# A change to a kernel

A Trainium2 kernel in raw Bass. Each change is traced through the code before it is run; then its result is given, and at the end why.

## The inputs

From the reference program:

~~~python
kernel_name = 'mk_conv_seq_d2_conv_nchw96_r4_490bd8'
~~~

The reference program's inputs, by name, type and shape:

~~~text
x: float32 [4, 24, 64, 64]
L0_conv_rpb_table: float32 [225, 3]
L0_conv_qkv_w: float32 [72, 24]
L0_conv_qkv_b: float32 [72]
L0_conv_proj_w: float32 [24, 24]
L0_conv_proj_b: float32 [24]
L0_conv_norm1_g: float32 [24]
L0_conv_norm1_b: float32 [24]
L0_conv_norm2_g: float32 [24]
L0_conv_norm2_b: float32 [24]
L0_conv_pin_w: float32 [126, 24]
L0_conv_dw_w: float32 [126, 1, 3, 3]
L0_conv_pout_w: float32 [24, 63]
L1_conv_w1: float32 [24, 24]
L1_conv_b1: float32 [24]
L1_conv_g1: float32 [24]
L1_conv_be1: float32 [24]
L1_conv_m1: float32 [24]
L1_conv_v1: float32 [24]
L1_conv_wg: float32 [48, 48]
L1_conv_bg: float32 [48]
L1_conv_gg: float32 [48]
L1_conv_beg: float32 [48]
L1_conv_mg: float32 [48]
L1_conv_vg: float32 [48]
L1_conv_w2: float32 [24, 48]
L1_conv_b2: float32 [24]
L1_conv_g2: float32 [24]
L1_conv_be2: float32 [24]
L1_conv_m2: float32 [24]
L1_conv_v2: float32 [24]
L1_conv_wf1: float32 [96, 24]
L1_conv_bf1: float32 [96]
L1_conv_wf2: float32 [24, 96]
L1_conv_bf2: float32 [24]
~~~

## The kernel

This version passes the check below. Parts that the changes do not touch are left out, as marked.

~~~python
from contextlib import ExitStack
import concourse.bass as bass
from concourse import mybir
F32 = mybir.dt.float32
F32R = mybir.dt.float32r
ALU = mybir.AluOpType
ACT = mybir.ActivationFunctionType
AX = mybir.AxisListType
B, C, H, W = 4, 24, 64, 64
NT = H * W
WS, SHIFT = 8, 4
NH, HD = 3, 8
HID = 63
# ... lines 14 to 16 left out
CH = 512
NCH = NT // CH
WT = WS * WS
NREG = 4
KX = BC + 1 + NREG
TOK = CH // 128
GR = TOK * 4
SPLIT = C // 2
# ... lines 25 to 41 left out
PACK_W = _at
PACK_LOADS = (0, PACK_AT["rpb"], PACK_AT["wproj"], PACK_W)
(V_N1G, V_N1B, V_B1, V_G1, V_BE1, V_M1, V_V1, V_B2, V_G2, V_BE2, V_M2, V_V2, V_BF2, V_BNEPS) = range(14)
PAD = 128
VW = 2 * HD + 2
RING = 4
def build(nc, xw, xt, feat, pack, out):
    scratch = nc.dram_tensor("scratch", [B, PAD + C * NT + PAD], F32, kind="Internal").ap()
    with ExitStack() as ctx:
        def sb(stack, name, shape, dt=F32):
            return stack.enter_context(nc.sbuf_tensor(name, shape, dt))
        def sem(name):
            return ctx.enter_context(nc.semaphore(name))
        psum = ctx.enter_context(nc.psum_tensor("psum", [128, 8 * 512], F32))
        def bank(n, cols=512):
            return psum[:, 512 * n:512 * n + cols]
        pk = sb(ctx, "pk", [128, PACK_W])
# ... lines 59 to 66 left out
        var = sb(ctx, "var", [128, 2, GR])
        rstd = sb(ctx, "rstd", [128, 2, GR])
# ... lines 69 to 76 left out
        mx = sb(ctx, "mx", [128, 2, 2, 2 * NH])
        def wt(name, c0=0, c1=None):
            r, c = PACK[name]
            a = PACK_AT[name]
            return pk[0:r, a + c0:a + (c if c1 is None else c1)]
        def vec(n):
            return wt("vecs", n, n + 1)
        wca, wcb = wt("pina"), wt("pinb")
# ... lines 85 to 87 left out
        kmv = sb(att, "kmv", [128, 2, 2, WS, NH, WT])
        stq = sb(att, "stq", [128, 2, 2, WS, 128])
        xtok = sb(att, "xtok", [128, RING, GR * C])
        cen = sb(att, "cen", [128, 2, GR, C])
        xhat = sb(att, "xhat", [128, TOK, BC])
        xs = sb(att, "xs", [KX, 2, CH])
        val = sb(att, "val", [128, 2, TOK, 2, 2, NH, VW])
        diff = sb(att, "diff", [128, 2, 2 * NH, 2, WT])
# ... lines 96 to 128 left out
                    (sta2[:, :], stb2[:, :]), (sta[:, 0, :], stb[:, 0, :]))[b][n]
        stacked = [sta[0:BC, 1, :], stb[0:BC, 1, :]]
        x_in = [sem(f"x_in{n}") for n in range(RING)]
        channels_in = [sem(f"channels_in{n}") for n in range(RING)]
        rows_in, first_in, rpb_in, weights_in = (sem(n) for n in ("rows_in", "first_in", "rpb_in", "weights_in"))
# ... lines 134 to 139 stand in the diff
            xs_ready = (sem(n) for n in ("sum_ready", "mean_ready", "cen_ready", "sqr_ready", "ssq_ready", "var_ready",
                                         "rstd_ready", "xhat_ready", "xs_turned", "xs_ready"))
        x1_turned, sum2_ready, cen2_ready, sqr2_ready, ssq2_ready, var2_ready, rstd2_ready = (
            sem(n) for n in ("x1_turned", "sum2_ready", "cen2_ready", "sqr2_ready", "ssq2_ready", "var2_ready",
                             "rstd2_ready"))
        root_ready = sem("root_ready")
        gained_ready, norm2_ready, y_ready = sem("gained_ready"), sem("norm2_ready"), sem("y_ready")
        y_stored = [sem(f"y_stored{par}") for par in range(2)]
        x1_stored = [sem(f"x1_stored{par}") for par in range(2)]
        q_made, k_made, stq_ready, kmv_ready = (sem(n) for n in ("q_made", "k_made", "stq_ready", "kmv_ready"))
        v_made, val_ready = sem("v_made"), sem("val_ready")
        scores_made, max_ready, diff_ready, turned, probs_ready, mixed = (
            sem(n) for n in ("scores_made", "max_ready", "diff_ready", "turned", "probs_ready", "mixed"))
        rz_ready, ot_ready, out_turned, mt_ready, projected, x1s_ready = (
            sem(n) for n in ("rz_ready", "ot_ready", "out_turned", "mt_ready", "projected", "x1s_ready"))
        bordered, edged = ([sem(f"{name}{n}") for n in range(2)] for name in ("bordered", "edged"))
        pads_in, stack_in = sem("pads_in"), [[sem(f"stack_in{n}{b}") for b in range(B)] for n in range(2)]
        conv_made, gelu_ready, gated_ready = sem("conv_made"), sem("gelu_ready"), sem("gated_ready")
        pout_made, x2_ready, w1_made, h_ready = sem("pout_made"), sem("x2_ready"), sem("w1_made"), sem("h_ready")
        h_doubled = sem("h_doubled")
        gg_ready, gf_full, gf_high = sem("gg_ready"), sem("gf_full"), sem("gf_high")
        weights_high, x3_sum, x3_high = sem("weights_high"), sem("x3_sum"), sem("x3_high")
        weights_split = sem("weights_split")
        hpart_ready, hmin_ready = sem("hpart_ready"), sem("hmin_ready")
        near_ready, xj_ready, wg_made = sem("near_ready"), sem("xj_ready"), sem("wg_made")
        gf_low = [sem(f"gf_low{p}") for p in range(2)]
        w2_made, x3_ready, wf1_made, wf2_made, yo_ready = (
            sem(n) for n in ("w2_made", "x3_ready", "wf1_made", "wf2_made", "yo_ready"))
# ... lines 168 to 174 stand in the diff
            if isinstance(count, int) and count <= 0:
                return
            eng.wait_ge(s, count)
        def chunk(buf, n):
            return buf[:, bass.ts(n, CH)]
        def own_rows(p):
            return slice(64 * p, 64 * p + 64)
        def other_rows(p):
            return slice(64 * (1 - p), 64 * (1 - p) + 64)
        def identity_of(p, par):
            rows = other_rows(p)
            dst = stq[rows, par, p].rearrange("k w (j q) -> k (w j) q", q=WT)
            return dst, wt("eye", rows.start, rows.stop)[rows].unsqueeze(1).to_broadcast([64, 2 * WS, WT])
        def positions_of(p, par):
# ... lines 189 to 198 stand in the diff
            return 16 * (4 if par else 5) * (b + 1)
        def store_y(queue, m):
            b, i = divmod(m, 2)
            queue.wait_ge(y_ready, m + 1)
            tokens = scratch[b, PAD:PAD + C * NT].rearrange("(t c) -> t c", c=C)
            def rows_of(row, groups):
                part = tokens[W * row:W * (row + 8 * groups)]
                return part.rearrange("(g p k) c -> p g (k c)", g=groups, k=TOK)
# ... lines 207 to 215 left out
        def load_stack(queue, b, n):
            c0, c1 = STACKS[n]
            for y in range(3):
                src = scratch[b]
                off = PAD + (y - 1) * W - 1 + c0 * NT
                src = bass.AP(src.tensor, src.offset + off, [[NT, c1 - c0], [1, 3], [1, NT]])
                at = 3 * SPLIT * y
                queue.dma_start(stack(n, b)[at:at + 3 * SPLIT], src).then_inc(stack_in[n][b], 16)
        block = ctx.enter_context(nc.Block())
        @block.sync
        def _(sp):
            p0, p1, p2, p3 = PACK_LOADS
            def load_tokens(m):
                if m >= RING:
                    sp.wait_ge(cen_ready, m - RING + 1)
                sp.dma_start(xtok[:, m % RING], xt[:, GR * C * m:GR * C * (m + 1)]).then_inc(x_in[m % RING], 16)
            def load_channels(m):
                if m >= RING:
                    sp.wait_ge(x1s_ready, m - RING + 1)
                sp.dma_start(xin[:, m % RING], chunk(xw, m)).then_inc(channels_in[m % RING], 16)
            def store_x1(m):
                b, i = divmod(m, 2)
                sp.wait_ge(x1s_ready, m + 1)
                for g in range(4):
                    src, r0 = x1s[C * g:C * g + C, i], 32 * i + 8 * g - SHIFT
                    dst = x1[C * b:C * b + C]
                    if r0 < 0:
                        sp.dma_start(dst[:, H - SHIFT:H], src[:, 0:SHIFT]).then_inc(x1_stored[i], 16)
                        sp.dma_start(dst[:, 0:8 - SHIFT], src[:, SHIFT:8]).then_inc(x1_stored[i], 16)
                    else:
                        sp.dma_start(dst[:, r0:r0 + 8], src).then_inc(x1_stored[i], 16)
            def wait_for_y(b):
                for par in range(2):
                    sp.wait_ge(y_stored[par], y_count(par, b))
# ... lines 250 to 257 stand in the diff
            for m in range(RING):
                load_channels(m)
            sp.dma_start(bass.AP(scratch.tensor, 0, [[2 * PAD + C * NT, B], [PAD + C * NT, 2], [1, PAD]]),
                         feat[1:2, 0:2 * B * PAD].rearrange("o (b e n) -> (o b) e n", b=B, e=2))\
                .then_inc(pads_in, 16)
            for m in range(NCH):
                if m + RING < NCH:
                    load_tokens(m + RING)
                if m >= 3:
                    store_y(sp, m - 3)
# ... lines 268 to 271 left out
                if m in (4, 6):
                    if m == 4:
                        sp.wait_ge(pads_in, 16)
                    b = m // 2 - 2
                    wait_for_y(b)
                    load_stack(sp, b, 0)
                    load_stack(sp, b, 1)
            store_y(sp, 5)
            store_x1(6)
            wait_for_y(2)
            sp.wait_ge(scores_made, WS * NCH)
            load_stack(sp, 2, 0)
            load_stack(sp, 2, 1)
            store_x1(7)
            wait_for_y(3)
            sp.wait_ge(conv_made, NCH)
            load_stack(sp, 3, 0)
            load_stack(sp, 3, 1)
            out_rows = out.rearrange("b c h w -> (b c) (h w)")
            def place_xj(c):
                sp.wait_ge(xj_ready, c + 1)
                for p in range(2):
                    own, other = slice(G2 * p, G2 * p + G2), slice(G2 * (1 - p), G2 * (1 - p) + G2)
                    sp.dma_start(chunk(stacked[p], c)[other], xj[own, c % 2, :]).then_inc(xj_in[c % 2], 16)
            for c in (1, 2, 3):
                place_xj(c)
            for c in range(NCH):
                if c + 4 < NCH:
                    place_xj(c + 4)
                sp.wait_ge(yo_ready, c + 1)
                sp.dma_start(out_rows[:, c * CH:(c + 1) * CH], yo[:, c % 2, :]).then_inc(stored[c % 2], 16)
            for par in range(2):
                sp.wait_ge(stored[par], 16 * (NCH // 2))
# ... lines 305 to 310 stand in the diff
            blocks = val.rearrange("k a t p j h c -> k (a t p j h) c")
            for w in range(2):
                l = g.memset(blocks[64 * w:64 * w + 64, :, 2 * HD + w:2 * HD + w + 1], 1.0)
            l.then_inc(value_ones, 1)
            pool.wait_ge(first_in, 16)
            pool.wait_ge(queries_zeroed, 1)
            pool.wait_ge(value_ones, 1)
            for p in range(2):
                g.tensor_copy(*identity_of(p, 0))
            pool.wait_ge(rpb_in, 16)
            g.tensor_copy(*positions_of(1, 0)).then_inc(consts_ready, 1)
            pool.wait_ge(consts_ready, 1)
            g.memset(stq[:, 1], 0.0).then_inc(queries_zeroed, 1)
            g.memset(power[:], -0.5)
            g.memset(mt[:], 1.0).then_inc(filled, 1)
            def centre(m):
                pool.wait_ge(sum_ready, m + 1)
                g.tensor_scalar(mean[:, :], sums[:, 0, :], 1.0 / C, None, ALU.mult).then_inc(mean_ready, 1)
                pool.wait_ge(mean_ready, m - 1)
                g.tensor_tensor(cen[:, m % 2], xtok[:, m % RING].rearrange("p (g c) -> p g c", c=C),
                                mean[:, :].unsqueeze(2).to_broadcast([128, GR, C]), ALU.subtract).then_inc(cen_ready, 1)
            def first_norm(m):
                pool.wait_ge(var_ready, m + 1)
                pool.wait_ge(xhat_ready, m)
                g.tensor_tensor(rstd[:, 0, :], var[:, 0, :], power[:, :], ALU.pow).then_inc(rstd_ready, 1)
                pool.wait_ge(rstd_ready, m + 1)
                pool.wait_ge(xs_turned, m)
                g.tensor_tensor(xhat[:, :, :].rearrange("p k (r c) -> p (k r) c", c=C), cen[:, m % 2],
                                rstd[:, 0, :].unsqueeze(2).to_broadcast([128, GR, C]), ALU.mult).then_inc(xhat_ready, 1)
            def second_norm(m):
                b, par = divmod(m, 2)
                pool.wait_ge(cen2_ready, m + 1)
                g.tensor_tensor(gained[:, :, :], cen2[:, par],
                                wt("gain2").unsqueeze(1).to_broadcast([128, GR, C]), ALU.mult)\
                    .then_inc(gained_ready, 1)
                pool.wait_ge(var2_ready, m + 1)
                g.tensor_tensor(rstd[:, 1, :], var[:, 1, :], power[:, :], ALU.pow).then_inc(rstd2_ready, 1)
# ... lines 348 to 350 left out
                g.tensor_tensor(cen2[:, par], gained[:, :, :],
                                rstd[:, 1, :].unsqueeze(2).to_broadcast([128, GR, C]), ALU.mult).then_inc(norm2_ready, 1)
                pool.wait_ge(norm2_ready, m + 1)
                if b:
                    pool.wait_ge(y_stored[par], y_count(par, b - 1))
                g.tensor_tensor(ytok[:, par].rearrange("p g (k c) -> p k g c", c=C),
                                cen2[:, par].rearrange("p (k g) c -> p k g c", g=4),
                                wt("shift2").unsqueeze(1).unsqueeze(1).to_broadcast([128, TOK, 4, C]), ALU.add)\
                    .then_inc(y_ready, 1)
            def edges(b):
                for n in range(2):
                    image = stack(n, b).rearrange("k (h w) -> k h w", w=W)
                    pool.wait_ge(stack_in[n][b], 48)
                    def mask(part, side):
                        return g.tensor_scalar(part, part, wt("edge", side, side + 1), None, ALU.mult)
                    mask(image[:, 0, :], 2)
                    mask(image[:, H - 1, :], 3).then_inc(bordered[n], 1)
                    pool.wait_ge(bordered[n], b + 1)
# ... lines 369 to 389 stand in the diff
                    edges(0)
            edges(1)
            second_norm(6)
            second_norm(7)
            edges(2)
            edges(3)
            def low_f(c):
                pool.wait_ge(gf_high, 3 * c + 3)
                g.tensor_tensor(gfr[:, c % 2, 2, 1, :], gf[:, c % 2, 2, :], gfr[:, c % 2, 2, 0, :].bitcast(F32),
                                ALU.subtract).then_inc(gf_low[1], 1)
            for c in range(NCH):
                low_f(c)
# ... lines 402 to 418 stand in the diff
                l.then_inc(v_made, 1)
            def turn_xhat(m, at=6):
                pe.wait_ge(xhat_ready, m + 1)
                for k in range(TOK):
                    l = nc.tensor.transpose(bank(at)[0:BC, 128 * k:128 * k + 128], xhat[:, k, :], wt("eye"))
                l.then_inc(xs_turned, 1)
            def turn_x1(m):
                pe.wait_ge(x1s_ready, m + 1)
                rows = x1s[:, m % 2].rearrange("b r w -> b (r w)").rearrange("b (p k) -> b k p", k=TOK)
                for k in range(TOK):
                    l = nc.tensor.transpose(bank(6)[:, BC * k:BC * k + BC], rows[:, k, :],
                                            wt("eye", 0, BC)[0:BC])
# ... lines 431 to 442 stand in the diff
                    for p in range(2):
                        l = mm(s[:, NH * WT * p:NH * WT * (p + 1)], stq[:, m % 2, p, 2 * pair + w, :],
                               kmv[:, m % 2, p, 2 * pair + w].rearrange("k h n -> k (h n)"), start=True, stop=True)
                    l.then_inc(scores_made, 1)
            def turn(t):
                pe.wait_ge(diff_ready, t + 1)
                wait(pe, probs_ready, t)
                for k in range(2 * NH):
                    l = nc.tensor.transpose(psum[:, 1024 + 128 * k:1024 + 128 * k + 128],
                                            diff[:, t % 2, k].rearrange("p w n -> p (w n)"), wt("eye"))
                l.then_inc(turned, 1)
            def mix(m, l):
                t, half = 4 * m + l, l // 2
                if l == 0:
                    pe.wait_ge(val_ready, m + 1)
                if l % 2 == 0:
                    wait(pe, ot_ready, 2 * m + half - 1)
                pe.wait_ge(probs_ready, t + 1)
                o = bank(4 + half)
                for k in range(2 * NH):
                    p, h = divmod(k, NH)
                    at = 2 * VW * (6 * (l % 2) + k)
                    x = mm(o[:, at:at + 2 * VW], pt[:, t % 2, 128 * k:128 * k + 128], val[:, m % 2, l, p, :, h, :],
                           start=True, stop=True)
                x.then_inc(mixed, 1)
            def turn_out(m):
                pe.wait_ge(ot_ready, 2 * m + 2)
                for k in range(TOK):
                    l = nc.tensor.transpose(bank(7)[0:BC, 128 * k:128 * k + 128], ot[:, m % 2, BC * k:BC * k + BC],
                                            wt("eye"))
# ... lines 473 to 478 stand in the diff
                for l in range(4):
                    t = 4 * m + l
                    if not last or l < 3:
                        turn(t + 1)
                    if l < 2:
# ... lines 484 to 486 left out
                    if l == 0 and not last:
                        make_k(m + 1)
# ... lines 489 to 503 left out
                    else:
                        if l == 2 and m >= 1:
                            turn_out(m - 1)
                        if l == 2 and m + 2 < NCH:
# ... lines 508 to 511 left out
                            turn_xhat(m + 2)
                        if l == 3:
                            if m + 2 < NCH:
                                make_q(m + 2)
                            if m >= 1:
                                project(m - 1)
# ... lines 518 to 533 stand in the diff
                b, c = divmod(u, NCH)
                if c == 0:
                    pe.wait_ge(edged[0], b + 1)
                    pe.wait_ge(edged[1], b + 1)
                wait(pe, gated_ready, u - 3)
                mm(bank(u % 4), wca, chunk(stack(0, b), c), start=True, stop=False)
                mm(bank(u % 4), wcb, chunk(stack(1, b), c), start=False, stop=True).then_inc(conv_made, 1)
            def gated_out(n):
                pe.wait_ge(gated_ready, (B - 1) * NCH + n + 1)
                wait(pe, x2_ready, n - 1)
                for p in range(2):
                    l = mm(bank(4 + n % 2)[0:BC], wt("pout", BC * p, BC * p + BC), chunk(gated[:, p, :], n),
                           start=(p == 0), stop=(p == 1))
                l.then_inc(pout_made, 1)
            def first_product(n):
                pe.wait_ge(x2_ready, n + 1)
                wait(pe, h_doubled, n - 1)
                mm(bank(6 + n % 2)[0:BC], wt("w1"), chunk(x2, n), start=True, stop=True).then_inc(w1_made, 1)
# ... lines 552 to 571 left out
            def grapher_in_first():
                for p in range(2):
                    mm(bank(p)[0:BC], wt("wgh", BC * p, BC * p + BC), chunk(stacked[0], 0), start=True, stop=False)
                pe.wait_ge(xj_ready, 1)
                for p in range(2):
                    mm(bank(p)[0:BC], wt("wgx", BC * p, BC * p + BC), xj[:, 0, :], start=False, stop=True)\
                        .then_inc(wg_made, 1)
            def grapher_in(c):
                pe.wait_ge(xj_in[c % 2], 32 * ((c + 1) // 2))
                wait(pe, gg_ready, 2 * c)
                for p in range(2):
                    mm(bank(p)[0:BC], wt("wg", BC * p, BC * p + BC), chunk(stacked[p], c),
                       start=True, stop=True).then_inc(wg_made, 1)
            PARTS = ((0, 0), (1, 0), (0, 1))
            def grapher_out(c):
                wait(pe, x3_ready, c)
                for p in range(2):
                    pe.wait_ge(gg_ready, 2 * c + p + 1)
                    l = mm(bank(2)[0:BC], wt("w2", BC * p, BC * p + BC), gg[:, c % 2, p, :],
                           start=(p == 0), stop=(p == 1))
                l.then_inc(w2_made, 1)
            def mlp_in(c):
                pe.wait_ge(x3_ready, c + 1)
                wait(pe, gf_full, 3 * c)
                for f in range(3):
                    for n, (part, x_part) in enumerate(PARTS):
                        l = mm(bank(3 + f), wf1r[:, part, 128 * f:128 * f + 128], x3r[:, c % 2, x_part, :],
                               start=(n == 0), stop=(n == 2))
                    l.then_inc(wf1_made, 1)
            def mlp_out(c):
                wait(pe, yo_ready, c)
                for f in range(3):
# ... lines 604 to 607 left out
                    for n, (part, g_part) in enumerate(PARTS):
                        l = mm(bank(6)[0:BC], wf2r[:, part, BC * f:BC * f + BC], gfr[:, c % 2, f, g_part, :],
                               start=(f == 0 and n == 0), stop=(f == 2 and n == 2))
                l.then_inc(wf2_made, 1)
            for f in range(3):
                l = mm(bank(3)[:, f:f + 1], wt("wf1", 128 * f, 128 * f + 128), col(T2), start=True, stop=True)
# ... lines 614 to 630 left out
        def _(act):
            a = nc.scalar.activation
            def square(k, m):
                centred, consumed, done = ((cen_ready, ssq_ready, sqr_ready), (cen2_ready, ssq2_ready, sqr2_ready))[k]
                act.wait_ge(centred, m + 1)
                wait(act, consumed, m)
                a(sqr[:, k], (cen2 if k else cen)[:, m % 2], ACT.Square).then_inc(done, 1)
            def take_xs(m, at=6):
                act.wait_ge(xs_turned, m + 1)
                wait(act, v_made, m - 1)
# ... lines 641 to 659 stand in the diff
                    l = a(dst, src, ACT.Copy, scale=own)
                if p:
                    l.then_inc(kmv_ready, 1)
            def take_v(m, at=6):
                act.wait_ge(v_made, m + 1)
                wait(act, mixed, 4 * (m - 1))
                if m < 2:
                    act.wait_ge(value_ones, 1)
                for w in range(2):
                    rows = slice(64 * w, 64 * w + 64)
                    dst = val[rows, m % 2].rearrange("k t p j h c -> k (t p j h) c")[:, :, HD * w:HD * w + HD]
                    l = a(dst, bank(at)[rows, 0:TOK * BC].rearrange("k (x d) -> k x d", d=HD), ACT.Copy)
                l.then_inc(val_ready, 1)
            def take_out(m):
                act.wait_ge(out_turned, m + 1)
                wait(act, projected, m)
                if m == 0:
                    act.wait_ge(filled, 1)
                a(mt[0:BC, :], bank(7)[0:BC], ACT.Copy).then_inc(mt_ready, 1)
            def exps(t):
                act.wait_ge(turned, t + 1)
                wait(act, mixed, t - 1)
                a(pt[:, t % 2, :], psum[:, 1024:1024 + 768], ACT.Exp).then_inc(probs_ready, 1)
            def attend(m):
                last = m == NCH - 1
                for l in range(4):
                    if not last or l < 3:
                        exps(4 * m + l + 1)
# ... lines 688 to 692 left out
                    if l == 2 and m >= 2:
                        square(1, m - 2)
                    if l == (1 if last else 2) and m >= 1:
                        take_out(m - 1)
                    if l == 2 and m + 2 < NCH:
                        take_xs(m + 2)
                    if l == 3 and m + 3 < NCH:
# ... lines 700 to 724 stand in the diff
                act.wait_ge(w1_made, n + 1)
                for x, done in zip(stacked, (h_ready, h_doubled)):
                    a(chunk(x, n), bank(6 + n % 2)[0:BC], ACT.Identity, bias=col(T1), scale=col(S1)).then_inc(done, 1)
            def gelu_c(u):
                act.wait_ge(conv_made, u + 1)
                wait(act, gated_ready, u - 3)
                a(gel[:, u % 4, :], bank(u % 4)[0:64], ACT.Gelu).then_inc(gelu_ready, 1)
            act.wait_ge(folded, 1)
            square(1, 6)
# ... lines 734 to 736 left out
            for u in range(2, B * NCH):
                gelu_c(u)
                if u == 3:
                    square(1, 7)
# ... lines 741 to 749 left out
            def gelu_g(c):
                wait(act, w2_made, c - 1)
                for p in range(2):
                    act.wait_ge(wg_made, 2 * c + p + 1)
                    a(gg[:, c % 2, p, :], bank(p)[0:BC], ACT.Gelu, bias=col(TG), scale=col(SG)).then_inc(gg_ready, 1)
            def gelu_f(c):
                wait(act, wf2_made, c - 1)
                for f in range(3):
                    act.wait_ge(wf1_made, 3 * c + f + 1)
                    a(gf[:, c % 2, f, :], bank(3 + f), ACT.Gelu, bias=small[:, BF + f:BF + f + 1]).then_inc(gf_full, 1)
                for f in range(3):
                    act.wait_ge(gf_full, 3 * c + f + 1)
                    a(gfr[:, c % 2, f, 0, :], gf[:, c % 2, f, :], ACT.Copy).then_inc(gf_high, 1)
# ... lines 763 to 770 left out
        def _(dve):
            v = nc.vector
            def add_up(k, m):
                if k == 0:
                    dve.wait_ge(x_in[m % RING], 16 * (m // RING + 1))
                    wait(dve, cen_ready, min(m, 2))
                    wait(dve, mean_ready, m - 2)
                    src, done = xtok[:, m % RING].rearrange("p (g c) -> p g c", c=C), sum_ready
                else:
                    dve.wait_ge(x1_turned, m + 1)
                    wait(dve, cen2_ready, m)
                    src, done = bank(6)[:, 0:TOK * BC].rearrange("p (g c) -> p g c", c=C), sum2_ready
                v.tensor_reduce(sums[:, k, :], src, AX.X, ALU.add).then_inc(done, 1)
                return src
            def centre(k, m):
                src = add_up(k, m)
                summed, done, dst = ((sum_ready, cen_ready, cen), (sum2_ready, cen2_ready, cen2))[k]
                if k:
                    wait(dve, y_ready, m - 1)
                dve.wait_ge(summed, m + 1)
                v.scalar_tensor_tensor(dst[:, m % 2], sums[:, k, :].unsqueeze(2).to_broadcast([128, GR, C]), -1.0 / C,
                                       src, ALU.mult, ALU.add).then_inc(done, 1)
            def variance(k, m):
                squared_, summed, done, rooted = ((sqr_ready, ssq_ready, var_ready, rstd_ready),
                                                  (sqr2_ready, ssq2_ready, var2_ready, rstd2_ready))[k]
                dve.wait_ge(squared_, m + 1)
                v.tensor_reduce(squares[:, k, :], sqr[:, k], AX.X, ALU.add).then_inc(summed, 1)
# ... lines 798 to 809 stand in the diff
                slot = t % 2
                for w in range(2):
                    dve.wait_ge(scores_made, 2 * t + w + 1)
                    v.tensor_reduce(mx[:, slot, w, :], bank(w, 2 * NH * WT).rearrange("p (g n) -> p g n", n=WT), AX.X,
                                    ALU.max).then_inc(max_ready, 1)
                wait(dve, turned, t - 1)
                dve.wait_ge(max_ready, 2 * t + 2)
                both = psum[:, 0:1024].rearrange("p (w s) -> p w s", w=2)[:, :, 0:2 * NH * WT]
                v.tensor_tensor(diff[:, slot], both.rearrange("p w (g n) -> p g w n", n=WT),
                                mx[:, slot].rearrange("p w g -> p g w").unsqueeze(3)
                                .to_broadcast([128, 2 * NH, 2, WT]), ALU.subtract).then_inc(diff_ready, 1)
            def divide(m, half):
                g = 2 * m + half
                dve.wait_ge(mixed, 2 * g + 2)
                o = bank(4 + half, 24 * VW).rearrange("p (n j c) -> p n j c", j=2, c=VW)
                v.reciprocal(rz[:, half], o[:, :, 0, 2 * HD:VW]).then_inc(rz_ready, 1)
                dve.wait_ge(rz_ready, g + 1)
                wait(dve, out_turned, m - 1)
                for j in range(2):
                    rows = slice(64 * j, 64 * j + 64)
                    l = v.tensor_tensor(ot[rows, m % 2, 2 * BC * half:2 * BC * (half + 1)]
                                        .rearrange("p (n w d) -> p n w d", w=2, d=HD),
                                        o[rows, :, j, 0:2 * HD].rearrange("p n (w d) -> p n w d", d=HD),
                                        rz[rows, half].unsqueeze(3).to_broadcast([64, 12, 2, HD]), ALU.mult)
                l.then_inc(ot_ready, 1)
            def residual(m):
                b, par = divmod(m, 2)
                dve.wait_ge(projected, m + 1)
                dve.wait_ge(channels_in[m % RING], 16 * (m // RING + 1))
                if b:
                    dve.wait_ge(x1_stored[par], x1_count(par, b - 1))
                    dve.wait_ge(x1_turned, m - 1)
                src = bank(7)[0:BC].rearrange("p (w r s) -> p w r s", r=WS, s=WS)
                add = xin[:, m % RING].rearrange("p (w r s) -> p w r s", r=WS, s=WS)
                dst = x1s[:, par]
                cut = WS - SHIFT
                v.tensor_tensor(dst[:, :, SHIFT:W - cut].rearrange("p r (w s) -> p w r s", s=WS),
                                src[:, 0:WS - 1], add[:, 0:WS - 1], ALU.add)
                v.tensor_tensor(dst[:, :, W - cut:W], src[:, WS - 1, :, 0:cut], add[:, WS - 1, :, 0:cut], ALU.add)
                v.tensor_tensor(dst[:, :, 0:SHIFT], src[:, WS - 1, :, cut:], add[:, WS - 1, :, cut:], ALU.add)\
                    .then_inc(x1s_ready, 1)
            def attend(m):
# ... lines 852 to 858 left out
                if m + 2 < NCH:
                    variance(0, m + 2)
                ahead(1)
                if m >= 2:
                    centre(1, m - 2)
# ... lines 864 to 866 left out
                divide(m, 0)
                if last:
                    residual(m - 1)
                if m >= 2:
                    variance(1, m - 2)
# ... lines 872 to 892 stand in the diff
            attend(0)
            dve.wait_ge(weights_in, 16)
            dve.wait_ge(roots_ready, 1)
            v.reciprocal(small[0:BC, R1:RG + 1], small[0:BC, R1:RG + 1]).then_inc(folding, 1)
            dve.wait_ge(folding, 1)
            norms = ((S1, R1, vec(V_G1), vec(V_B1), vec(V_M1), vec(V_BE1), T1),
                     (S2, R2, vec(V_G2), vec(V_B2), vec(V_M2), vec(V_BE2), T2),
                     (SG, RG, wt("vecs_g", 1, 2), wt("vecs_g", 0, 1), wt("vecs_g", 3, 4), wt("vecs_g", 2, 3), TG))
            for s, r, gain, b0, average, beta, t in norms:
                v.tensor_tensor(col(s), col(r), gain, ALU.mult)
                l = v.tensor_tensor(col(t), b0, average, ALU.subtract)
            l.then_inc(folding, 1)
            dve.wait_ge(folding, 2)
            for s, r, gain, b0, average, beta, t in norms:
                l = v.scalar_tensor_tensor(col(t), col(t), col(s), beta, ALU.mult, ALU.add)
            v.tensor_tensor(wca, wca, wt("dwa"), ALU.mult)
            v.tensor_tensor(wcb, wcb, wt("dwb"), ALU.mult).then_inc(folded, 1)
            for m in range(1, NCH):
                attend(m)
            def gate(u):
                b, c = divmod(u, NCH)
                dve.wait_ge(gelu_ready, u + 1)
                v.tensor_tensor(gated[64 * (b % 2):64 * (b % 2) + 64, b // 2, c * CH:(c + 1) * CH],
                                bank(u % 4)[64:128], gel[:, u % 4, :], ALU.mult).then_inc(gated_ready, 1)
            def split_weights():
                dve.wait_ge(conv_made, 3 * NCH)
                split = ((wf1r, "wf1"), (wf2r, "wf2"))
                for parts, name in split:
                    l = v.tensor_copy(parts[:, 0, :], wt(name))
                l.then_inc(weights_high, 1)
                dve.wait_ge(weights_high, 1)
                for parts, name in split:
                    l = v.tensor_tensor(parts[:, 1, :], wt(name), parts[:, 0, :].bitcast(F32), ALU.subtract)
# ... lines 926 to 929 left out
            def parity_minima(n):
                dve.wait_ge(h_ready, n + 1)
                here = chunk(stacked[0], n)
                part = hmin if n == 0 else hpart[:, n % 2]
                v.tensor_reduce(part[:, :, :], here.rearrange("p (r q w) -> p q w r", q=2, w=W), AX.X, ALU.min)\
# ... lines 935 to 941 left out
            def nearest(c):
                par = c % 2
                if c == 2:
                    dve.wait_ge(wg_made, 2)
                else:
                    wait(dve, xj_in[par], 32 * (c // 2 - 1 + par))
                wait(dve, xj_ready, c - 1)
                for q in range(2):
                    wm = wmin[:, 8 * c:8 * c + 8, :].rearrange("p (r q) x -> p q r x", q=2)[:, q]
                    v.tensor_tensor(near[:, par].rearrange("p (r q) (w x) -> p q r w x", q=2, x=2)[:, q],
# ... lines 952 to 958 left out
            def second_residual(n):
                dve.wait_ge(pout_made, n + 1)
                if n == 0:
                    for par in range(2):
                        dve.wait_ge(x1_stored[par], x1_count(par, B - 1))
# ... lines 964 to 995 left out
            v.tensor_tensor(small[:, BF:BF + 3], bank(3)[:, 0:3], wt("bf1"), ALU.add).then_inc(shift_ready, 1)
            def add_shortcut(c):
                par = c % 2
# ... lines 999 to 1002 left out
                wait(dve, wf1_made, 3 * (c - 1))
                v.tensor_copy(x3r[:, par, 0, :], x3[:, par, :]).then_inc(x3_high, 1)
# ... lines 1005 to 1007 left out
            def finish(c):
                dve.wait_ge(wf2_made, c + 1)
                wait(dve, stored[c % 2], 16 * (c // 2))
                v.tensor_scalar(yo[:, c % 2, :], bank(6)[0:BC], vec(V_BF2), None, ALU.add).then_inc(yo_ready, 1)
            def low_f(c):
                par = c % 2
# ... lines 1014 to 1029 left out
def lay_out(a):
    import numpy as np
    f = np.float32
    def blocks(w, rows=None, cols=None):
# ... lines 1034 to 1054 left out
    for b in range(B):
        rows = slice(C * b, C * b + C)
# ... lines 1057 to 1062 left out
        pair, j = divmod(b, 2)
        p["wk"][BC, 32 * b + C:32 * b + C + NREG] = MASKED
        for r in range(NREG):
            at = 2 * (r // 2 if pair == 0 else 0) + (r % 2 if j == 1 else 0)
# ... lines 1067 to 1072 left out
        for h in range(NH):
            at = 2 * HD * (NH * pair + h) + HD * j
# ... lines 1075 to 1086 left out
    at = (y[:, None] - y[None, :] + WS - 1) * (2 * WS - 1) + z[:, None] - z[None, :] + WS - 1
# ... lines 1088 to 1100 left out
    for part in range(2):
        outs, src = slice(64 * part, 64 * part + HID), slice(HID * part, HID * part + HID)
# ... lines 1103 to 1108 left out
    for rows, y, z in stack_rows():
        p["edge"][rows] = (z != 0, z != 2, y != 0, y != 2)
    pack = np.zeros((128, PACK_W), f)
# ... lines 1112 to 1124 left out
~~~

## The check

Each version is built for the chip and then run in the instruction-level simulator with its race detector on. The run must end, and the outputs must be finite and agree with the reference within bounds. A version can fail by a data race, a semaphore race, a deadlock, NaN or inf, wrong values, a read of memory that it has not written, or a refusal by the build. The simulator fills memory that was never written with NaN and refuses most reads of bytes that still belong to an earlier tile.

## Change 1, to the kernel above

~~~diff
--- before.py
+++ after.py
@@ -134,6 +134,9 @@
         queries_zeroed, values_zeroed, value_ones, consts_ready, filled = (
             sem(n) for n in ("queries_zeroed", "values_zeroed", "value_ones", "consts_ready", "filled"))
         rpb_ready = sem("rpb_ready")
+        one_ready = sem("one_ready")
+        first_k_made, first_q_made, first_keys, first_queries = (
+            sem(n) for n in ("first_k_made", "first_q_made", "first_keys", "first_queries"))
         roots_ready, folding, folded = sem("roots_ready"), sem("folding"), sem("folded")
         shift_made, shift_ready = sem("shift_made"), sem("shift_ready")
         sum_ready, mean_ready, cen_ready, sqr_ready, ssq_ready, var_ready, rstd_ready, xhat_ready, xs_turned, \
@@ -168,7 +171,7 @@
         xj_in = [sem(f"xj_in{par}") for par in range(2)]
         stored = [sem(f"stored{par}") for par in range(2)]
         S1, T1, S2, T2, SG, TG, BF = 0, 1, 2, 3, 4, 5, 6
-        R1, R2, RG, ROOT = 9, 10, 11, 12
+        R1, R2, RG, ONE, SPARE = 9, 10, 11, 12, 13
         def col(n, rows=BC):
             return small[0:rows, n:n + 1]
         def wait(eng, s, count):
@@ -189,10 +192,15 @@
             rows = other_rows(p)
             dst = kmv[rows, par, p].rearrange("k w h n -> k w (h n)")
             return dst, wt("rpb")[rows].unsqueeze(1).to_broadcast([64, WS, NH * WT])
-        def keys_of(p, h, par):
+        def keys_of(p, h, par, w0=0, w1=WS):
             rows = own_rows(p)
-            return (kmv[rows, par, p, :, h, :], bank(7)[rows].rearrange("k (w n) -> k w n", n=WT),
-                    wt("scales", h, h + 1)[rows])
+            return (kmv[rows, par, p, w0:w1, h, :],
+                    bank(7)[rows, WT * w0:WT * w1].rearrange("k (w n) -> k w n", n=WT), wt("scales", h, h + 1)[rows])
+        def queries_of(r, par, w0=0, w1=WS):
+            p, j = divmod(r, 2)
+            rows = slice(32 * r, 32 * r + 32)
+            return (stq[rows, par, p, w0:w1, WT * j:WT * j + WT],
+                    bank(6)[rows, WT * w0:WT * w1].rearrange("k (w n) -> k w n", n=WT), wt("scales", 3, 4)[rows])
         def y_count(par, b):
             return 16 * (1 if par else 3) * (b + 1)
         def x1_count(par, b):
@@ -250,8 +258,8 @@
             load_tokens(0)
             sp.dma_start(pk[:, p0:p1], pack[:, p0:p1]).then_inc(first_in, 16)
             sp.dma_start(xs[BC:KX, :, :], feat.rearrange("k (i n) -> k i n", i=2)).then_inc(rows_in, 16)
+            sp.dma_start(pk[:, p1:p2], pack[:, p1:p2]).then_inc(rpb_in, 16)
             load_tokens(1)
-            sp.dma_start(pk[:, p1:p2], pack[:, p1:p2]).then_inc(rpb_in, 16)
             load_tokens(2)
             sp.dma_start(pk[:, p2:p3], pack[:, p2:p3]).then_inc(weights_in, 16)
             load_tokens(3)
@@ -305,6 +313,7 @@
         @block.gpsimd
         def _(pool):
             g = nc.gpsimd
+            g.memset(col(ONE, 128), 1.0).then_inc(one_ready, 1)
             g.memset(stq[:, 0], 0.0).then_inc(queries_zeroed, 1)
             g.memset(val[:], 0.0).then_inc(values_zeroed, 1)
             pool.wait_ge(values_zeroed, 1)
@@ -369,21 +378,21 @@
                     mask(image[:, :, 0:1], 0)
                     mask(image[:, :, W - 1:W], 1).then_inc(edged[n], 1)
             pool.wait_ge(filled, 1)
-            centre(2)
+            first_norm(1)
             pool.wait_ge(queries_zeroed, 2)
-            pool.wait_ge(cen_ready, 3)
+            pool.wait_ge(xhat_ready, 2)
             for p in range(2):
-                g.tensor_copy(*identity_of(p, 1))
-            for p in range(2):
-                l = g.tensor_copy(*positions_of(p, 1))
+                l = g.tensor_copy(*identity_of(p, 1))
             l.then_inc(consts_ready, 1)
             pool.wait_ge(consts_ready, 2)
-            pool.wait_ge(weights_in, 16)
+            centre(2)
             for m in range(NCH):
                 if m + 2 < NCH:
                     first_norm(m + 2)
                 if m + 3 < NCH:
                     centre(m + 3)
+                if m == 2:
+                    pool.wait_ge(weights_in, 16)
                 if m >= 2:
                     second_norm(m - 2)
                 if m == 6:
@@ -402,17 +411,21 @@
         @block.tensor
         def _(pe):
             mm = nc.tensor.matmul
+            def first_qk():
+                pe.wait_ge(xs_ready, 1)
+                pe.wait_ge(rows_in, 16)
+                for half in range(2):
+                    part = slice(256 * half, 256 * half + 256)
+                    mm(bank(7)[:, part], wt("wk"), xs[:, 0, part], start=True, stop=True).then_inc(first_k_made, 1)
+                    mm(bank(6)[:, part], wt("wq"), xs[:, 0, part], start=True, stop=True).then_inc(first_q_made, 1)
             def make_q(m):
                 pe.wait_ge(xs_ready, m + 1)
-                if m < 2:
-                    pe.wait_ge(rows_in, 16)
                 mm(bank(6), wt("wq"), xs[:, m % 2, :], start=True, stop=True).then_inc(q_made, 1)
             def make_k(m):
                 wait(pe, x1s_ready, m - 2)
                 mm(bank(7), wt("wk"), xs[:, m % 2, :], start=True, stop=True).then_inc(k_made, 1)
             def make_v(m, at=6):
-                if m:
-                    pe.wait_ge(stq_ready, m + 1)
+                wait(pe, stq_ready, m)
                 for t in range(TOK):
                     l = mm(bank(at)[:, BC * t:BC * t + BC], xs[:, m % 2, 128 * t:128 * t + 128], wt("wv"),
                            start=True, stop=True)
@@ -431,12 +444,15 @@
                 l.then_inc(x1_turned, 1)
             def scores(m, pair):
                 t = 4 * m + pair
-                if pair == 0:
-                    pe.wait_ge(stq_ready, m + 1)
-                    pe.wait_ge(kmv_ready, m + 1)
-                    if m < 2:
-                        pe.wait_ge(consts_ready, m + 1)
-                        pe.wait_ge(rpb_ready, 1)
+                if m == 0 and pair % 2 == 0:
+                    pe.wait_ge(first_queries, pair // 2 + 1)
+                    pe.wait_ge(first_keys, pair // 2 + 1)
+                if m and pair == 0:
+                    pe.wait_ge(stq_ready, m)
+                    pe.wait_ge(kmv_ready, m)
+                if m < 2 and pair == 0:
+                    pe.wait_ge(consts_ready, m + 1)
+                    pe.wait_ge(rpb_ready, m + 1)
                 wait(pe, diff_ready, t)
                 for w in range(2):
                     s = bank(w, 2 * NH * WT)
@@ -473,6 +489,8 @@
                 l.then_inc(out_turned, 1)
             def project(m):
                 pe.wait_ge(mt_ready, m + 1)
+                if m == 0:
+                    pe.wait_ge(weights_in, 16)
                 mm(bank(7)[0:BC], wt("wproj"), mt[:, :], start=True, stop=True).then_inc(projected, 1)
             def attend(m):
                 last = m == NCH - 1
@@ -518,16 +536,15 @@
                     mix(m, l)
             pe.wait_ge(first_in, 16)
             turn_xhat(0)
-            make_q(0)
-            make_k(0)
+            first_qk()
             make_v(0, 5)
-            turn_xhat(1, 4)
             scores(0, 0)
-            make_q(1)
             turn(0)
             scores(0, 1)
-            pe.wait_ge(weights_in, 16)
-            pe.wait_ge(filled, 1)
+            turn_xhat(1, 4)
+            pe.wait_ge(first_queries, 2)
+            make_q(1)
+            pe.wait_ge(first_keys, 2)
             for m in range(NCH):
                 attend(m)
             def convolve(u):
@@ -641,19 +658,24 @@
                 a(xs[0:BC, m % 2, :], bank(at)[0:BC], ACT.Identity, bias=vec(V_N1B), scale=vec(V_N1G))\
                     .then_inc(xs_ready, 1)
             def take_q(m):
-                act.wait_ge(q_made, m + 1)
+                act.wait_ge(q_made, m)
                 wait(act, scores_made, WS * (m - 1))
                 if m < 2:
                     act.wait_ge(queries_zeroed, m + 1)
                 for r in range(4):
-                    p, j = divmod(r, 2)
-                    rows = slice(32 * r, 32 * r + 32)
-                    l = a(stq[rows, m % 2, p, :, WT * j:WT * j + WT],
-                          bank(6)[rows].rearrange("k (w n) -> k w n", n=WT), ACT.Copy,
-                          scale=wt("scales", 3, 4)[rows])
+                    dst, src, own = queries_of(r, m % 2)
+                    l = a(dst, src, ACT.Copy, scale=own)
                 l.then_inc(stq_ready, 1)
+            def take_first_q():
+                act.wait_ge(queries_zeroed, 1)
+                for half in range(2):
+                    act.wait_ge(first_q_made, half + 1)
+                    for r in range(4):
+                        dst, src, own = queries_of(r, 0, 4 * half, 4 * half + 4)
+                        l = a(dst, src, ACT.Copy, scale=own)
+                    l.then_inc(first_queries, 1)
             def take_k(m, p):
-                act.wait_ge(k_made, m + 1)
+                act.wait_ge(k_made, m)
                 wait(act, scores_made, WS * (m - 1))
                 for h in range(NH):
                     dst, src, own = keys_of(p, h, m % 2)
@@ -700,25 +722,28 @@
                         square(0, m + 3)
                     if l == 3 and m + 2 < NCH:
                         take_q(m + 2)
-            def root(m):
-                act.wait_ge(var_ready, m + 1)
-                wait(act, xhat_ready, m)
-                a(rstd[:, 0, :], var[:, 0, :], ACT.Sqrt).then_inc(root_ready, 1)
+            act.wait_ge(one_ready, 1)
+            a(col(SPARE, 128), col(ONE, 128), ACT.Sqrt)
             square(0, 0)
-            root(0)
-            square(0, 1)
+            act.wait_ge(var_ready, 1)
+            a(rstd[:, 0, :], var[:, 0, :], ACT.Sqrt).then_inc(root_ready, 1)
             act.wait_ge(first_in, 16)
-            take_xs(0)
-            root(1)
             a(col(R1), vec(V_V1), ACT.Sqrt, bias=vec(V_BNEPS))
             a(col(R2), vec(V_V2), ACT.Sqrt, bias=vec(V_BNEPS))
             a(col(RG), wt("vecs_g", 4, 5), ACT.Sqrt, bias=vec(V_BNEPS)).then_inc(roots_ready, 1)
-            take_q(0)
+            a(col(SPARE + 1, 128), col(ONE, 128), ACT.Exp)
+            take_xs(0)
+            square(0, 1)
+            take_first_q()
+            act.wait_ge(rpb_in, 16)
+            for p in range(2):
+                l = a(*positions_of(p, 1), ACT.Copy)
+            l.then_inc(rpb_ready, 1)
             take_v(0, 5)
+            exps(0)
             take_xs(1, 4)
+            take_q(1)
             square(0, 2)
-            take_q(1)
-            exps(0)
             for m in range(NCH):
                 attend(m)
             def normed(n):
@@ -798,12 +823,11 @@
                 dve.wait_ge(summed, m + 1)
                 wait(dve, rooted, m)
                 v.tensor_scalar(var[:, k, :], squares[:, k, :], 1.0 / C, LN_EPS, ALU.mult, ALU.add).then_inc(done, 1)
-            def normalise(m):
-                dve.wait_ge(root_ready, m + 1)
+            def first_normalise():
+                dve.wait_ge(root_ready, 1)
                 v.reciprocal(rstd[:, 0, :], rstd[:, 0, :]).then_inc(rstd_ready, 1)
-                dve.wait_ge(rstd_ready, m + 1)
-                wait(dve, xs_turned, m)
-                v.tensor_tensor(xhat[:, :, :].rearrange("p k (r c) -> p (k r) c", c=C), cen[:, m % 2],
+                dve.wait_ge(rstd_ready, 1)
+                v.tensor_tensor(xhat[:, :, :].rearrange("p k (r c) -> p (k r) c", c=C), cen[:, 0],
                                 rstd[:, 0, :].unsqueeze(2).to_broadcast([128, GR, C]), ALU.mult)\
                     .then_inc(xhat_ready, 1)
             def subtract_max(t):
@@ -872,21 +896,23 @@
                 ahead(3)
                 if not last and m >= 1:
                     residual(m - 1)
+            def take_first_k(half):
+                dve.wait_ge(first_k_made, half + 1)
+                for p in range(2):
+                    for h in range(NH):
+                        dst, src, own = keys_of(p, h, 0, 4 * half, 4 * half + 4)
+                        l = v.tensor_scalar(dst, src, own, None, ALU.mult)
+                l.then_inc(first_keys, 1)
             centre(0, 0)
+            variance(0, 0)
+            first_normalise()
             centre(0, 1)
-            variance(0, 0)
-            normalise(0)
-            variance(0, 1)
             dve.wait_ge(rpb_in, 16)
             v.tensor_copy(*positions_of(0, 0)).then_inc(rpb_ready, 1)
-            normalise(1)
             dve.wait_ge(first_in, 16)
-            dve.wait_ge(k_made, 1)
-            for p in range(2):
-                for h in range(NH):
-                    dst, src, own = keys_of(p, h, 0)
-                    l = v.tensor_scalar(dst, src, own, None, ALU.mult)
-            l.then_inc(kmv_ready, 1)
+            take_first_k(0)
+            variance(0, 1)
+            take_first_k(1)
             add_up(0, 2)
             subtract_max(0)
             subtract_max(1)
~~~

### Trace

1. The hunks in order.
- Semaphores: adds one_ready, first_k_made, first_q_made, first_keys, first_queries.
- Columns of `small`: ROOT becomes ONE=12, SPARE=13; SPARE+1=14 is also used.
- `keys_of` gains a window range in bank 7; `queries_of` is new, on bank 6.
- SP: the rpb load moves before load_tokens(1).
- Pool: a memset of ONE; first_norm(1) moves here; `positions_of(p, 1)` leaves; centre(2) comes later; the weights_in wait moves to m == 2.
- PE: `first_qk` writes banks 7 and 6 in halves; the counts of make_v and scores shift; weights_in moves into project(0); the start is reordered.
- ACT: take_q and take_k counts shift, `take_first_q` is new, warm-up activations are added, positions for par 1 are written here with an rpb_ready increment, and exps(0) comes before take_xs(1).
- DVE: normalise becomes first_normalise; `take_first_k(half)` is new, with variance(0, 1) between its halves.

2. Shifted counts. make_q(0) and make_k(0) are gone, so make_q(1) brings q_made to 1, and take_q(1) waits for 1. take_q(1) brings stq_ready to 1; make_v(1) and scores(1) wait for 1. A middle trip, m=4: take_q(4) waits q_made 4, which the fourth make_q gives. Last, m=7: both are 7. k_made and kmv_ready follow the same shift, with tile 0 outside them. make_v(0, 5) has count 0, which `wait` drops. The counts agree.

3. Do the window halves cover the scores of tile 0? Pairs 0 and 1 read windows 0 to 3, pairs 2 and 3 read windows 4 to 7. scores waits for `first_queries` and `first_keys` at pair//2+1, that is 1 and then 2. Half 0 writes w 0:4 and half 1 writes w 4:8. This closes.

4. The first norm. DVE's variance(0,0) waits sqr_ready 1. ACT's root waits var_ready 1, and the reciprocal raises rstd_ready to 1. variance(0,1) waits rstd_ready 1 before overwriting var. Pool's first_norm(1) waits var_ready 2, xhat_ready 1 and xs_turned 1, so rstd and xhat are free. `filled` covers power. centre(2) overwrites cen[:,0] after sum_ready 3, which DVE issues after first_normalise and after its sqr_ready 1 wait. centre(3) writes cen[:,1] only after first_norm(2) has waited xhat_ready 2. All ordered.

5. Deadlock? DVE's take_first_k(0) needs first_k_made 1, from PE after xs_ready 1. ACT's take_xs(0) needs first_in and xs_turned 1, neither depending on DVE beyond first_normalise. ACT's square(0,1) needs cen_ready 2, from DVE's centre(0,1), issued before take_first_k. variance(0,1) then gets sqr_ready 2. PE's scores(0,0), turn(0), scores(0,1), turn_xhat(1,4) get diff_ready 1, then xhat_ready 2 from pool. ACT's exps(0) needs turned 1, already issued by PE. No cycle in the printed lines.

6. Banks 4, 5 and 6 after the reorder. exps(0) now precedes take_xs(1, 4): can mix(0,0), writing bank 4 after probs_ready 1, overrun that read? Before attend(0), PE runs make_q(1), whose `pe.wait_ge(xs_ready, m + 1)` is 2, and take_xs(1) gives it. Closed. Bank 5 is read by take_v(0,5) before val_ready 1, which mix waits for. make_q(1) overwrites bank 6 after `first_queries` 2, and make_k(1) bank 7 after `first_keys` 2. Closed.

7. What happens inside banks 7 and 6 between the halves? PE issues
`mm(bank(7)[:, part], wt("wk"), ...).then_inc(first_k_made, 1)` for columns 0:256, then bank 6 columns 0:256, then bank 7 columns 256:512, then bank 6 columns 256:512. The loop contains no wait. DVE's take_first_k(0) starts at `dve.wait_ge(first_k_made, half + 1)`, value 1, met after the first matmul. It reads `bank(7)[rows, 0:256]` for rows 0:64 and 64:128, three heads each. The second K matmul writes bank 7 on all 128 partitions. A 512-column fp32 bank is 2 KiB, so both halves lie in one bank and in the same quadrants. Is the read of half 0 ordered against the write of half 1? DVE does not wait for first_k_made 2 until take_first_k(1), and PE does not wait for first_keys before its second K matmul. Neither side orders the other.

8. The same for bank 6: `act.wait_ge(first_q_made, half + 1)` with half=0 lets ACT read bank 6 columns 0:256 while PE may write columns 256:512 of bank 6. No wait on first_queries precedes that matmul. The Trainium skill's PSUM page says a TensorE write and a VectorE or ScalarE read in one bank and quadrant at the same time is a collision error even at disjoint columns, and that the guard must be by bank and quadrant, not by address. Separate column ranges do not close this.

9. Can timing hide it? After K half 0 only Q half 0 stands between it and K half 1, while DVE makes six reads of up to 256 elements per partition. If DVE is already waiting at its semaphore, the reads fall on or beside the K half 1 write. If DVE is late, for instance held by rpb_in, bank 7 may escape, but ACT has only its own queries_zeroed and cen_ready waits before reading bank 6. The pair stays unordered on every schedule.

10. `rpb_ready`: DVE increments it after positions_of(0,0), ACT after `positions_of(p, 1)`. ACT's chain reaches DVE only through cen_ready 2, before DVE's copy, so the two increments are unordered. scores(0,0) waits for 1. Its data is safe, since first_keys 1 was waited just before and DVE issues that after the copy. Still, either increment may be the one that takes the value to 1; whether that is a semaphore race, when PE already knows DVE's increment through `first_keys` 1, is left here as a doubt.

11. Remaining places. ONE is written by pool before one_ready; SPARE is only written. The width of `small` is left out, so column 14 cannot be judged. project(0) waits weights_in before wproj; pool waits for it at m=2 before second_norm(0); take_out(0) waits filled. par 1 positions are read only by scores(1), behind rpb_ready 2. ACT may write SBUF from pk after rpb_in. Legal.

12. Weighing. The unordered pair in banks 7 and 6 holds on every schedule and is met in the first tile, as soon as half 0 is ready. The rpb_ready pair comes later, after take_first_q, and its data is protected. The forecast is a data race by PSUM bank conflict, with the semaphore race as second candidate.

Verdict before the run: it fails with a data race (chance of passing: 17 in 100).

### Result

The version failed with a data race.

~~~text
PsumBankConflict: PSUM bank conflict (core 0): DVE READ(psum) and the earlier PE WRITE(psum) both use PSUM bank 7, partitions 0-31, and nothing orders them: the earlier instruction is PE instruction #7 and engine DVE is only synchronized with PE instructions through #5.
Prior Instruction I-471 :  PE Matmult out=[dt.float32@psum_set+3840:[[4096, 128], [1, 256]]] in=[dt.float32@xs_set+256:[[1024, 101], [1, 256]], dt.float32@pk_set+256:[[3086, 101], [1, 128]]] start_tensor_calc=True stop_tensor_calc=True tile_size=(128, 128) tile_position=(0, 0)  update:S[first_k_made]++1
Current Instruction I-2430 : DVE TensorScalarPtr wait:S[first_k_made]>=1 out=[dt.float32@kmv_set:[[6144, 64], [192, 4], [1, 64]]] in=[dt.float32@psum_set+3584:[[4096, 64], [1, 256]], dt.float32@pk_set+480:[[3086, 64], [1, 1]]] op0=AluOpType.mult reverse0=False op1=AluOpType.bypass reverse1=False apply_transpose=False is_tensor_scalar_addr=False is_scalar_tensor_tensor=False is_tensor_tensor_scan=False negate_second_output=False 
~~~

## Trying a fix

Steps 7 and 8 found this: PE #7 is K half 1 at `psum_set+3840`, DVE reads half 0 at 3584, and its `first_k_made` wait reaches only PE #5. The Q halves repeat it in bank 6. Separate banks keep the halves' overlap. Step 10's `rpb_ready` doubt can be removed too.

~~~diff
--- before.py
+++ after.py
@@ -193,13 +193,13 @@
             dst = kmv[rows, par, p].rearrange("k w h n -> k w (h n)")
             return dst, wt("rpb")[rows].unsqueeze(1).to_broadcast([64, WS, NH * WT])
-        def keys_of(p, h, par, w0=0, w1=WS):
+        def keys_of(p, h, par, w0=0, w1=WS, at=7):
             rows = own_rows(p)
             return (kmv[rows, par, p, w0:w1, h, :],
-                    bank(7)[rows, WT * w0:WT * w1].rearrange("k (w n) -> k w n", n=WT), wt("scales", h, h + 1)[rows])
-        def queries_of(r, par, w0=0, w1=WS):
+                    bank(at)[rows, WT * w0:WT * w1].rearrange("k (w n) -> k w n", n=WT), wt("scales", h, h + 1)[rows])
+        def queries_of(r, par, w0=0, w1=WS, at=6):
             p, j = divmod(r, 2)
             rows = slice(32 * r, 32 * r + 32)
             return (stq[rows, par, p, w0:w1, WT * j:WT * j + WT],
-                    bank(6)[rows, WT * w0:WT * w1].rearrange("k (w n) -> k w n", n=WT), wt("scales", 3, 4)[rows])
+                    bank(at)[rows, WT * w0:WT * w1].rearrange("k (w n) -> k w n", n=WT), wt("scales", 3, 4)[rows])
         def y_count(par, b):
             return 16 * (1 if par else 3) * (b + 1)
@@ -417,6 +417,8 @@
                 for half in range(2):
                     part = slice(256 * half, 256 * half + 256)
-                    mm(bank(7)[:, part], wt("wk"), xs[:, 0, part], start=True, stop=True).then_inc(first_k_made, 1)
-                    mm(bank(6)[:, part], wt("wq"), xs[:, 0, part], start=True, stop=True).then_inc(first_q_made, 1)
+                    mm(bank(7 - 4 * half)[:, part], wt("wk"), xs[:, 0, part], start=True, stop=True)\
+                        .then_inc(first_k_made, 1)
+                    mm(bank(6 - 2 * half)[:, part], wt("wq"), xs[:, 0, part], start=True, stop=True)\
+                        .then_inc(first_q_made, 1)
             def make_q(m):
                 pe.wait_ge(xs_ready, m + 1)
@@ -453,5 +455,6 @@
                 if m < 2 and pair == 0:
                     pe.wait_ge(consts_ready, m + 1)
-                    pe.wait_ge(rpb_ready, m + 1)
+                if m == 1 and pair == 0:
+                    pe.wait_ge(rpb_ready, 2)
                 wait(pe, diff_ready, t)
                 for w in range(2):
@@ -542,6 +545,6 @@
             turn(0)
             scores(0, 1)
+            pe.wait_ge(first_queries, 2)
             turn_xhat(1, 4)
-            pe.wait_ge(first_queries, 2)
             make_q(1)
             pe.wait_ge(first_keys, 2)
@@ -672,5 +675,5 @@
                     act.wait_ge(first_q_made, half + 1)
                     for r in range(4):
-                        dst, src, own = queries_of(r, 0, 4 * half, 4 * half + 4)
+                        dst, src, own = queries_of(r, 0, 4 * half, 4 * half + 4, 6 - 2 * half)
                         l = a(dst, src, ACT.Copy, scale=own)
                     l.then_inc(first_queries, 1)
@@ -901,5 +904,5 @@
                 for p in range(2):
                     for h in range(NH):
-                        dst, src, own = keys_of(p, h, 0, 4 * half, 4 * half + 4)
+                        dst, src, own = keys_of(p, h, 0, 4 * half, 4 * half + 4, 7 - 4 * half)
                         l = v.tensor_scalar(dst, src, own, None, ALU.mult)
                 l.then_inc(first_keys, 1)
~~~

K uses banks 7 and 3, Q uses 6 and 4. `turn(0)` reuses bank 3 only after `diff_ready` 1, which DVE raises after both K reads; `first_queries` 2 now precedes the bank 4 transpose. Tile 0 gets its positions through `first_keys`, while `rpb_ready` 2 counts both increments. No cycle appears in the printed waits. The remaining risk is a shifted count that relies on a left-out line, or a later fault that this stop hid. Chance of passing: 82 in 100.

The patched version passed the check.

The run confirms that both bank conflicts and the `rpb_ready` doubt are gone under the check; the patched version was not run on a chip. It cures the fault, giving up only `turn_xhat(1, 4)` starting before ACT has read the second Q half. The `rpb_ready` hunk was not tested alone. "Tile 0 gets its positions through `first_keys`" is half true: Pool's `positions_of(1, 0)` comes through `consts_ready` 1.

## Why change 1 failed

The rule is that two engines' accesses to one PSUM bank and quadrant need an order even at disjoint columns. Before the change, one 512-column matmul filled bank 7 and DVE waited for `k_made` 1; ACT waited for `q_made` in the same way.

A chip can be harmed: the Trainium skill's PSUM page says a TensorE write beside a VectorE read in one bank and quadrant raises PSUM_COLLISION, and colliding reads mostly get wrong data. That needs actual overlap in time; not run.

The trace in hindsight. The forecast was right. Step 7 decided it: "Neither side orders the other" is the message's pair. Step 8's bank 6 twin has the same form and is not named by the message; the patched version moves its second half to bank 4.

Step 9 is false in "only its own queries_zeroed and cen_ready waits": ACT also waits `first_q_made` 1 and, in `square(0, 1)`, `ssq_ready` 1. Step 10 is false in "only through cen_ready 2": ACT also waited for `var_ready` 1 and `ssq_ready` 1 from DVE. `first_q_made` 1 reaches only Q half 0, and none of the other waits orders Q half 1; all of these DVE increments precede DVE's rpb copy. So both conclusions stand.

The first run did not reach step 10's `rpb_ready` doubt. ACT's increment was ordered neither after the wait for 1 nor after DVE's increment, but `first_keys` 1, waited just before, already shows DVE's increment, which alone meets the wait for 1, so this was no race. In the patched version the one wait counts both. Step 11 is false in "par 1 positions are read only by scores(1)": the scores of tiles 3, 5 and 7 read them too, later in PE's order, so the wait for `rpb_ready` 2 covers them as well. Step 11 left the width of `small` open; the patched version still uses column 14 and passed.

To carry over. When a PSUM product is split into halves so that a reader may start early, check that the halves share no bank and quadrant, or that the second write and the first read are ordered by a wait, in either direction. Also check what else already uses each newly borrowed bank.
